# A change to a kernel

A Trainium2 kernel in raw Bass. Each change is traced through the code before it is run; then its result is given, and at the end why.

## The inputs

The reference program's inputs, by name, type and shape:

~~~text
x: float32 [4, 512, 256]
ctx_1024: float32 [4, 1024, 256]
mask_1x1xSxS2_ik0: int32 [1, 1, 512, 1024]
L0_attn_w_qkv: float32 [256, 3072]
L0_attn_w_o: float32 [1024, 256]
L0_attn_log_p: float32 [16, 1, 1]
L0_attn_log_a: float32 [16, 1, 1]
L0_attn_w1: float32 [32, 32]
L0_attn_b1: float32 [32]
L0_attn_w2: float32 [32, 16]
L0_attn_b2: float32 [16]
L0_xattn_Wq: float32 [256, 256]
L0_xattn_Wk: float32 [256, 256]
L0_xattn_Wv: float32 [256, 256]
L0_xattn_Wo: float32 [256, 256]
L0_xattn_bo: float32 [256]
L0_ffn_Wq: float32 [256, 512]
L0_ffn_Wk: float32 [256, 512]
L0_ffn_Ws: float32 [256, 40]
L0_ffn_Wd: float32 [256, 40]
L0_ffn_Wv: float32 [5, 256, 64]
L0_ffn_Wo: float32 [5, 64, 256]
L1_attn_W_qkv: float32 [768, 256]
L1_attn_W_o: float32 [256, 256]
L1_xattn_w_q: float32 [256, 256]
L1_xattn_b_q: float32 [256]
L1_xattn_w_k: float32 [256, 256]
L1_xattn_b_k: float32 [256]
L1_xattn_w_v: float32 [256, 256]
L1_xattn_b_v: float32 [256]
L1_xattn_w_o: float32 [256, 256]
L1_xattn_b_o: float32 [256]
L1_ffn_gate_w: float32 [32, 256]
L1_ffn_gate_bias: float32 [32]
L1_ffn_w_gate: float32 [32, 128, 256]
L1_ffn_w_up: float32 [32, 128, 256]
L1_ffn_w_down: float32 [32, 256, 128]
L1_ffn_sh_gate: float32 [256, 256]
L1_ffn_sh_up: float32 [256, 256]
L1_ffn_sh_down: float32 [256, 256]
~~~

## The kernel

This version passes the check below. Parts that the changes do not touch are left out, as marked.

~~~python
import itertools
import numpy as np
import concourse.bass as bass
from concourse import mybir
from contextlib import ExitStack
F32 = mybir.dt.float32
BF16 = mybir.dt.bfloat16
I32 = mybir.dt.int32
ALU = mybir.AluOpType
ACT = mybir.ActivationFunctionType
AX = mybir.AxisListType
P = 128
# ... lines 13 to 16 left out
BANK = 512
# ... lines 18 to 26 left out
def rope_pair_tables():
# ... lines 28 to 33 left out
    dims = [d for _, width in HEAD_GROUPS for d in range(HD) for _ in range(width)]
# ... lines 35 to 38 left out
    def link(self, ins):
        self.n += 1
        ins.then_inc(self.sem, 1)
        self.eng.wait_ge(self.sem, self.n)
# ... lines 43 to 65 left out
class Attn16:
    def __init__(self, name, nk, causal, masked, rope, cross):
        self.name, self.nk, self.causal, self.masked, self.rope, self.cross = name, nk, causal, masked, rope, cross
        self.nj = nk // P
        self.halves = nk // BANK
        if cross:
            self.tiles = [("k", t, f) for t in range(2) for f in range(self.halves)] + [("q", 0, 0), ("q", 1, 0)]
            self.split_order = [0, 1, 4, 2, 3, 5]
# ... lines 74 to 80 stand in the diff
        if causal:
            self.s_tiles = [(i, 0, (i + 1) * P) for i in range(NI)]
            self.units = [[j] for j in range(self.nj)]
        else:
            self.s_tiles = [(i, f * BANK, BANK) for i in range(NI) for f in range(self.halves)]
            self.units = [[2 * u, 2 * u + 1] for u in range(self.nj // 2)]
        self.half = self.nj // 2
        self.steps = 4 * self.nj + self.half
        self.ns = len(self.s_tiles)
        self.slots, self.slots_to = self.slot_order()
        self.tile_slot = {x[1:]: k for k, x in enumerate(self.slots) if x[0] == "s"}
        self.den_slot = {x[1]: k for k, x in enumerate(self.slots) if x[0] == "den"}
# ... lines 93 to 98 stand in the diff
            out.append((2 * (t // self.nj), t % self.nj))
        if t >= self.half:
            out.append((2 * ((t - self.half) // self.nj) + 1, (t - self.half) % self.nj))
        return out
    def first_step(self, m):
        return m * self.half
    def turn(self, t):
        return sum(len(self.pairs_at(x)) for x in range(t))
    def slot_order(self):
        ns, lead = self.ns, 4
        rate = 2 * ns // self.half
# ... lines 110 to 112 left out
        for t in range(self.steps + 3):
            g, r = divmod(t - self.half - self.nj - 1, self.nj)
# ... lines 115 to 118 left out
            g, r = divmod(t - self.half - self.nj - 2, self.nj)
# ... lines 120 to 123 left out
    def rows_after(self, t):
        def ready(t):
            return sum(self.tile_slot[h, self.ns - 1] < self.slots_to[t] for h in range(NH)) if t >= 0 else 0
        return range(ready(t - 1) if t > 0 else 0, ready(t))
# ... lines 128 to 134 stand in the diff
CE = Attn16("E", CTX, False, True, False, True)
CFG = {"B": CB, "D": CD, "E": CE}
QPART = [0, 0, 0, 1, 1, 2]
KPART = [0, 1, 2, 0, 1, 0]
STACKED = 16 * (len(QPART) + len(KPART))
HEAD_GROUPS = [(0, 2), (2, 2), (4, 4)]
GROUP_AT = {8 * t + first: 3 * t + gr for t in range(2) for gr, (first, _) in enumerate(HEAD_GROUPS)}
# ... lines 142 to 148 left out
EARLY = {"A": [3, 2, 1], "B": [0, 1], "C": [0, 1, 2], "D": [0, 1], "E": [0, 1]}
def decoder(nc, io, out, rounds=B):
    ctx = ExitStack()
    with ctx:
# ... lines 153 to 163 left out
        ident = sb("ident", [P, P])
# ... lines 165 to 172 left out
        half = sb("half", [P, NI])
# ... lines 174 to 184 left out
        bkE = sb("bkE", [P, 2])
# ... lines 186 to 193 left out
        w1A = sb("w1A", [P, 2, 64])
# ... lines 195 to 200 left out
        ps = ctx.enter_context(nc.psum_tensor("ps", [P, 8, BANK], F32))
# ... lines 202 to 220 left out
        next_xn = sem("next_xn")
        next_tr = sem("next_tr")
        next_T = sem("next_T")
        w_loaded = {s: sem(f"w_loaded_{s}") for s in "BCDE"}
# ... lines 225 to 231 stand in the diff
            with ExitStack() as inner:
                return fn(lambda name, shape, dt=F32: inner.enter_context(nc.sbuf_tensor(name, shape, dt)))
        NVAL = 4
        def attn16_mem(sb2):
# ... lines 236 to 245 left out
            m.update(scope(lambda sb3: dict(QP=sb3("QP", [P, 3, 2, S], BF16), KP=sb3("KP", [P, 3, 2, CTX], BF16),
                                            val=sb3("val", [P, NVAL, BANK]), rope=sb3("rope", [P, BANK]), rest=sb3("rest", [P, BANK]))))
# ... lines 248 to 250 left out
            m["PT"] = sb2("PT", [P, 2, 2, 2, BANK])
# ... lines 252 to 255 left out
        slot_of = {s: n % 2 for n, s in enumerate(ORDER)}
        def W(stage, first, cols):
            return wbuf[:, slot_of[stage], first:first + cols]
        def ln_stats(ch, rows, var, early=()):
            for i in set(range(NI)) - set(early):
                last = nc.vector.bn_stats(out=st6[:, i, :], in_=rows(i))
# ... lines 262 to 266 left out
        def ln_scaled(dve, ch, rows, powered, n, done):
# ... lines 268 to 271 left out
            for i in range(NI):
                nc.vector.tensor_scalar(xn[:, i, :], rows(i), mv[:, i, 0:1], rstd[:, i:i + 1],
                                        ALU.subtract, ALU.mult).then_inc(done, 1)
        def add_residual(stage, i, start):
            nc.tensor.matmul(y_tile(ps, stage, i), ident[:, :], x[:, i, :], start=start, stop=False, skip_group_check=(stage != "C"))
        def ln_dve(dve, ch, n, before):
            if before == "A":
# ... lines 279 to 281 left out
            rows = lambda i: y_tile(ps, before, i)
            ln_stats(ch, rows, ln_var, EARLY[before])
            ln_scaled(dve, ch, rows, ln_pow, n, ln_xn)
# ... lines 285 to 290 left out
        def ln_pool(pool, n):
            pool.wait_ge(ln_var, n + 1)
            nc.gpsimd.tensor_tensor(rstd[:, :], mv[:, :, 1], half[:, :], ALU.pow).then_inc(ln_pow, 1)
        xnTA = wbuf[:, 0, 2560:2560 + KD * S].rearrange("p (k c) -> p k c", k=KD)
        def next_pool(pool):
            pool.wait_ge(next_var, 1)
            nc.gpsimd.tensor_tensor(rstd[:, :], mv[:, :, 1], half[:, :], ALU.pow).then_inc(next_pow, 1)
        def next_pe(pe, k, bank):
# ... lines 299 to 302 left out
        def next_act(act, k, bank):
            act.wait_ge(next_tr, k + 1)
            nc.scalar.activation(xnTA[:, k, :], ps[:, bank, :], ACT.Copy).then_inc(next_T, 1)
        def keep_warm(count, bank=7):
            for _ in range(count):
                nc.tensor.matmul(ps[:, bank, :], identb[:, :], mneg[:, 0, 0:BANK], start=True, stop=True)
# ... lines 309 to 319 left out
        def a16_sp(sp, c):
            m = M16
            g = lambda n: sm[c.name, n]
            sp.dma_start(m["KS"][KR:KST, :, :].rearrange("p h n -> p (h n)").bitcast(mybir.dt.uint16), io["k_unit"].partition_broadcast(3)).then_inc(g("k_ones"), 16)
            for kind, t, gr in c.moves:
                n = S if kind == "q" else c.nk
                stack, parts, order = (m["QS"], m["QP"], QPART) if kind == "q" else (m["KS"], m["KP"], KPART)
                last = max(k for k, e in enumerate(c.split_order) if c.tiles[e][:2] == (kind, t))
                sp.wait_ge(g("split"), last + 1)
                first, width = HEAD_GROUPS[gr]
                for r, a in enumerate(order):
                    sp.dma_start(stack[HD * r:HD * (r + 1), 8 * t + first:8 * t + first + width, 0:n],
                                 parts[HD * first:HD * (first + width), a, t, 0:n]).then_inc(g(f"stack_in{3 * t + gr}"), 16)
        def a16_pool(pool, ch, c):
            vp = M16["VP"][:, 0:c.nj, :, :].rearrange("p j h d -> p (j h) d")
            ch.link(nc.gpsimd.memset(vp[:, :, HD:32], 0.0))
            nc.gpsimd.memset(vp[:, :, HD:HD + 1], 1.0).then_inc(sm[c.name, "v_zero"], 1)
        def a16_pe(pe, c, n):
            m = M16
            g = lambda s: sm[c.name, s]
            src = ctxT if c.cross else xnT
# ... lines 341 to 347 left out
            def project(e):
                kind, t, f = c.tiles[e]
                if e >= c.banks_deep:
                    pe.wait_ge(g("val"), e - c.banks_deep + 1)
# ... lines 352 to 359 left out
                last.then_inc(g("proj"), 1)
            def values(j):
                if j >= 2:
                    pe.wait_ge(g("v_up"), j - 1)
                for e in range(2):
                    jt = 2 * j + e
                    o = ps[:, 6 + j % 2, e * DM:(e + 1) * DM]
                    for k in range(KD):
                        last = nc.tensor.matmul(o, src[:, k, jt * P:(jt + 1) * P],
                                                W(c.name, wv + k * DM, DM), start=(k == 0), stop=(k == KD - 1 and not c.masked))
                    if c.masked:
                        last = nc.tensor.matmul(o, ones[:, :], bvE[0:1, :], start=False, stop=True)
                last.then_inc(g("v_mm"), 1)
# ... lines 373 to 392 left out
            pe.wait_ge(g("v_up"), c.nj // 2)
            pe.wait_ge(g("val"), len(c.tiles))
            keep_warm(WARM_STACK)
            plain = not (c.causal or c.masked)
            def scores(k):
                _, h, e = c.slots[k]
                if h in GROUP_AT and e == 0:
                    pe.wait_ge(g(f"stack_in{GROUP_AT[h]}"), STACKED)
# ... lines 401 to 406 left out
                last.then_inc(g("slot_mm"), 1)
            def den_turned(k):
# ... lines 409 to 413 left out
                last.then_inc(g("slot_mm"), 1)
            def inverse_spread(k):
# ... lines 416 to 420 left out
                last.then_inc(g("slot_mm"), 1)
            def fill(first, end):
                for k in range(first, end):
                    if k >= 2:
                        pe.wait_ge(g("slot_free"), k - 1)
# ... lines 426 to 439 left out
            def scores_t(t, x):
                k = c.turn(t) + x
                mp, j = c.pairs_at(t)[x]
                if k == 0:
                    pe.wait_ge(g("k_ones"), 16)
# ... lines 445 to 448 left out
                q0 = j * P if c.causal else 0
                for e in range(2):
                    o = ps[:, 2 + 2 * (k % 2) + e, 0:S - q0]
                    h = 2 * mp + e
                    last = nc.tensor.matmul(o, m["KS"][0:KST, h, j * P:(j + 1) * P], m["QS"][0:KST, h, q0:S],
# ... lines 454 to 456 left out
                    if c.masked:
                        last = nc.tensor.matmul(o, identb[:, :], mnegT[:, j, :], start=False, stop=True)
                last.then_inc(g("st_mm"), 1)
            def weighted(t):
                pe.wait_ge(g("exp"), c.turn(t + 1))
                for mp, j in c.pairs_at(t):
                    if j == 0 and mp >= 2:
                        pe.wait_ge(g("o_up"), mp - 1)
                    q0 = j * P if c.causal else 0
                    for e in range(2):
                        h = 2 * mp + e
                        r = 32 * (h % 4)
                        last = nc.tensor.matmul(ps[r:r + 32, 6, q0:S], m["VP"][:, j, h, :], m["PT"][:, mp % 2, j % 2, e, 0:S - q0],
# ... lines 470 to 498 left out
            pe.wait_ge(g("slot_free"), c.norm_slot[2] + 1)
# ... lines 500 to 509 left out
            pe.wait_ge(g("slot_free"), c.norm_slot[3] + 1)
# ... lines 511 to 513 left out
        def a16_act(act, c, n):
            m = M16
            g = lambda s: sm[c.name, s]
            def val(e):
                kind, t, f = c.tiles[e]
                act.wait_ge(g("proj"), e + 1)
# ... lines 520 to 525 stand in the diff
                    nc.scalar.activation(o, ps[:, c.bank(e), :], ACT.Copy).then_inc(g("val"), 1)
            def values(j):
                act.wait_ge(g("v_mm"), j + 1)
                nc.scalar.activation(m["VP"][:, 2 * j:2 * j + 2, :, 0:HD],
                                     ps[:, 6 + j % 2, :].rearrange("p (j h d) -> p j h d", j=2, d=HD), ACT.Copy).then_inc(g("v_up"), 1)
            if c.cross:
                for e in range(4):
                    val(e)
            ln_act(act, n)
            act.wait_ge(g("v_zero"), 1)
            values(0)
            if c.cross:
                for e in (4, 5):
                    val(e)
            for j in range(1, c.nj // 2):
                values(j)
            def row(h):
                act.wait_ge(g("m_mm"), h + 1)
                nc.scalar.activation(m["QS"][KR:KST, h, :], ps[KR:KST, 7, :], ACT.Copy).then_inc(g("m_row"), 1)
            def exponent(t, x):
                k = c.turn(t) + x
# ... lines 547 to 554 left out
            def gather(t):
                for mp, j in c.pairs_at(t):
                    if j == c.nj - 1:
                        act.wait_ge(g("pv"), t + 1)
                        if mp == 0:
                            for gr in GROUP_AT.values():
                                act.wait_ge(g(f"stack_in{gr}"), STACKED)
                        r = 64 * (mp % 2)
                        nc.scalar.activation(m["OT"][r:r + 64, mp // 2, :], ps[r:r + 64, 6, :], ACT.Copy).then_inc(g("o_up"), 1)
            for h in c.rows_after(0):
                row(h)
            for t in range(c.steps):
                exponent(t, 0)
                if t:
                    for h in c.rows_after(t):
                        row(h)
                if len(c.pairs_at(t)) == 2:
                    exponent(t, 1)
                if t:
                    gather(t - 1)
            gather(c.steps - 1)
# ... lines 576 to 583 stand in the diff
            for k, e in enumerate(c.split_order):
                kind, t, f = c.tiles[e]
                if c.rope:
                    dve.wait_ge(g("proj"), e + 1)
                    b0 = c.bank(e)
                    if e >= 1:
                        dve.wait_ge(g("split"), e)
                    ch.link(nc.vector.tensor_tensor(m["rope"][:, :], ps[:, b0 + 1, :], sinD[:, :], ALU.mult))
                    ch.link(nc.vector.tensor_tensor(m["val"][:, e % NVAL, :], ps[:, b0, :], cosD[:, :], ALU.mult))
                    nc.vector.tensor_tensor(m["val"][:, e % NVAL, :], m["val"][:, e % NVAL, :], m["rope"][:, :], ALU.add).then_inc(g("val"), 1)
                dve.wait_ge(g("val"), e + 1)
                if c.masked and kind == "q":
                    ch.link(nc.vector.tensor_tensor(m["val"][:, e % NVAL, :], m["val"][:, e % NVAL, :], live[:, :], ALU.mult))
# ... lines 597 to 603 stand in the diff
                if c.masked:
                    nc.vector.tensor_tensor_reduce(ps[:, k % 2, 0:w], ps[:, k % 2, 0:w], mneg[:, i, f:f + w], 1.0, NEG, ALU.add, ALU.max,
                                                   m["mx"][:, h % 2, i, f // BANK:f // BANK + 1]).then_inc(g("slot_free"), 1)
                    return
                nc.vector.tensor_reduce(m["mx"][:, h % 2, i, f // BANK:f // BANK + 1], ps[:, k % 2, 0:w], AX.X, ALU.max,
                                        negate=True).then_inc(g("slot_free"), 1)
            def negated(h):
                dve.wait_ge(g("slot_free"), c.tile_slot[h, c.ns - 1] + 1)
                if c.halves == 2:
                    ch.link(nc.vector.tensor_tensor(m["nm"][:, :], m["mx"][:, h % 2, :, 0], m["mx"][:, h % 2, :, 1], ALU.max if c.masked else ALU.min))
# ... lines 614 to 616 left out
                parts(lambda a: m["nmp"][:, h % 2, :, a], nm, m["nr"][:, :], g("m_parts"))
                dve.wait_ge(g("m_parts"), h + 1)
            for k, slot in enumerate(c.slots):
                dve.wait_ge(g("slot_mm"), k + 1)
                if slot[0] == "s":
                    maximum(k)
                    if slot[2] == c.ns - 1:
                        negated(slot[1])
                elif slot[0] == "den":
                    nc.vector.reciprocal(m["rq"][:, :, :], ps[:, k % 2, 0:4 * NI].rearrange("p (i e) -> p i e", i=NI)).then_inc(g("slot_free"), 1)
                    dve.wait_ge(g("slot_free"), k + 1)
                    if slot[1]:
                        dve.wait_ge(g("slot_mm"), c.norm_slot[slot[1] - 1] + 1)
                    nc.vector.tensor_copy(m["rqs"][:, :, :, :], spread(m["rq"][:, :, :], 3, [P, NI, 4, 32])).then_inc(g("recip"), 1)
                else:
                    gq = slot[1]
                    nc.vector.tensor_tensor(m["ON"][:, gq, :], m["OT"][:, gq, :], ps[:, k % 2, :], ALU.mult).then_inc(g("slot_free"), 1)
# ... lines 634 to 643 left out
        def named(prefix, *names):
            if prefix in STAGES:
                for n in names:
                    sm[prefix, n] = sem(f"{n}_{prefix}")
# ... lines 648 to 666 left out
        def two_of_five(ch, v, groups, one, left, best, mask):
            first_largest(ch, v, groups, mask, best)
            ch.link(nc.vector.scalar_tensor_tensor(out=left, in0=mask, scalar=NEG, in1=v, op0=ALU.mult, op1=ALU.add))
            first_largest(ch, left, groups, one, best)
            ch.link(nc.vector.tensor_tensor(mask, mask, one, ALU.add))
        CH, CW, CN = 8, 64, 5
# ... lines 673 to 709 left out
        def c_pe(pe, _, n, st):
# ... lines 711 to 724 left out
            def project(x):
                if x >= 3:
                    pe.wait_ge(g("qk_up"), x - 2)
# ... lines 728 to 732 left out
                last.then_inc(g("qk_mm"), 1)
            def scores(s):
# ... lines 735 to 738 left out
                if i == 0:
                    pe.wait_ge(g("qk_up"), 2 * q + 2)
                if s >= 2:
                    pe.wait_ge(g("exp"), 2 * (s - 1))
                for e in range(2):
                    r = CW * e
                    nc.tensor.matmul(ps[:, 2 * (s % 2) + e, :], m["qk"][r:r + CW, q, i * P:(i + 1) * P], m["qk"][r:r + CW, 4 + q, :],
                                     start=True, stop=True).then_inc(g("s_mm"), 1)
            def turn(s):
# ... lines 748 to 754 left out
            def weighted(q):
                pe.wait_ge(g("pt_up"), 2 * NI * (q + 1))
                if q <= 1:
                    pe.wait_ge(g("v_up"), NI * (q + 1))
# ... lines 759 to 778 left out
            pe.wait_ge(g("qk_up"), 8)
# ... lines 780 to 814 left out
        def c_act(act, _, n, st):
# ... lines 816 to 819 left out
            for i in range(NI):
                act.wait_ge(g("xv_mm"), i + 1)
                nc.scalar.activation(m["xv"][:, i, :], ps[:, 1 + i, 0:320], ACT.Copy).then_inc(g("xv_up"), 1)
            for x, e in enumerate(C_TILES):
                act.wait_ge(g("qk_mm"), x + 1)
                nc.scalar.activation(m["qk"][:, e, :], ps[:, 5 + x % 3, :], ACT.Copy, scale=CW ** -0.5 if e < 4 else 1.0).then_inc(g("qk_up"), 1)
            def up(s):
                q, i = divmod(s, NI)
                for e in range(2):
# ... lines 829 to 831 left out
                    nc.scalar.activation(m["PT"][:, q % 2, e, :, i * P:(i + 1) * P],
                                         ps[:, 4 + e, :].rearrange("p (j q) -> p j q", j=NI), ACT.Copy).then_inc(g("pt_up"), 1)
# ... lines 834 to 850 left out
        def mix(ch, part, i, done):
# ... lines 852 to 856 left out
            half = m["part"][:, 0:2 * w].rearrange("p (e c) -> p e c", e=2)
            val = spread(m["xv"][:, i, :].rearrange("p (e k) -> p e k", e=CN), 2, shape)
# ... lines 859 to 862 left out
            nc.vector.tensor_tensor(m["V"][:, i, h0 * CW:(h0 + nh) * CW], half[:, 0, :], by[:, 4, :], ALU.add).then_inc(sm["C", "v_up"], 1)
            ch.eng.wait_ge(sm["C", "v_up"], done)
# ... lines 865 to 880 left out
        def c_dve(dve, ch, n, st):
# ... lines 882 to 889 left out
            def masked(s):
# ... lines 891 to 898 left out
            def maximum(s):
                for e in range(2):
                    x = 2 * s + e
                    dve.wait_ge(g("s_mm"), x + 1)
# ... lines 903 to 1063 left out
        def f_act(act, _, n, st):
# ... lines 1065 to 1068 left out
            for e in range(NE + NSH):
                if e in F_NEXT_T:
                    next_act(act, e - F_NEXT_T[0], 4 + e % 2)
                if e == NSH:
                    act.wait_ge(g("ct_mm"), 1)
                    nc.scalar.activation(m["cT"][:, :], ps[0:96, 5, :], ACT.Copy).then_inc(g("ct_up"), 1)
# ... lines 1075 to 1078 left out
        def f_dve(dve, ch, n, st):
            m = MF
            g = lambda s: sm["F", s]
            def gate():
# ... lines 1083 to 1111 left out
                ch.link(nc.vector.tensor_tensor(f2("rest"), f2("mb"), m["cp"][:, :, 0, :], ALU.subtract))
                ch.link(nc.vector.tensor_copy(m["cp"][:, :, 1, :], f2("rest")))
                nc.vector.tensor_tensor(m["cp"][:, :, 2, :], f2("rest"), m["cp"][:, :, 1, :], ALU.subtract).then_inc(g("comb"), 1)
# ... lines 1115 to 1135 left out
        EXTRA["F"] = dict(pe=f_pe, act=f_act, dve=f_dve, pool=lambda pool, *_: next_pool(pool), sp=f_sp)
        AH, AW = 16, 64
        AQ, AU = 16, 8
        A_TI = list(range(NI))[::-1]
        SA_R = [4, 2, 1, 1]
        CH_R = [8, 4, 4, 4]
        CHUNKS = [(i, r) for i in A_TI for r in range(0, AQ, CH_R[i])]
        NCHUNK = len(CHUNKS)
# ... lines 1144 to 1149 stand in the diff
        KT_A = AH * AW // P
        AC = 3 * AH * AW
        TRI_L = [(i + 1) * P for i in range(NI)]
        def a1_mem(sb2):
            return dict(V=sb2("a_V", [P, NI, AH * AW]), X=sb2("a_X", [P, 16 * S]), Y=sb2("a_Y", [P, NI * AQ * P]),
                        fin=sb2("a_fin", [P, 4, CH_MAX]), nm=sb2("a_nm", [P, 4, AQ]), den=sb2("a_den", [P, 4, AQ]))
        M2 = scope(a1_mem)
        spare = wbuf[:, 1, :]
        M2["wo"] = spare[:, 0:KT_A * DM].rearrange("p (t c) -> p t c", t=KT_A)
        M2["OT"] = spare[:, KT_A * DM:KT_A * (DM + P)].rearrange("p (t c) -> p t c", t=KT_A)
        M2["qk"] = M2["X"][:, :].rearrange("p (e c) -> p e c", e=16)
        M2["hid"] = [M2["X"][:, k * 4 * BANK:(k + 1) * 4 * BANK].rearrange("p (g c) -> p g c", g=4) for k in range(2)]
        M2["w"] = M2["Y"][:, 0:KD * AC].rearrange("p (k c) -> p k c", k=KD)
        M2["x"] = M2["Y"][:, KD * AC:KD * AC + NI * DM].rearrange("p (i c) -> p i c", i=NI)
        even = M2["Y"][:, :].rearrange("p (j q c) -> p j q c", j=NI, q=AQ)
        odd = M2["X"][:, 8 * BANK:16 * BANK].rearrange("p (j q c) -> p j q c", j=2, q=AQ)
        third = ctxT[:, :, :].rearrange("p k (q c) -> p (k q) c", c=P)
        M2["PT"] = {(i, j): even[:, j] if i % 2 else (odd[:, j] if j < 2 else third) for i in range(NI) for j in range(i + 1)}
        M2["rot"] = M2["fin"][:, 0, :].rearrange("p (a b c) -> p a b c", a=2, b=2)
        M2["Ss"] = [M2["fin"][:, 3, 0:4 * TRI_L[0]], M2["fin"][:, 3, 512:512 + 4 * TRI_L[1]], M2["fin"][:, 2, 0:4 * TRI_L[2]],
                    M2["fin"][:, 1, 0:4 * TRI_L[3]]]
        M1 = M2
        def chunk(n):
            i, r = CHUNKS[n]
            return i, r, CH_R[i], (i + 1) * P
        A_UNITS = [(n, q) for n, (i, _) in enumerate(CHUNKS) for q in range(0, CH_R[i], 2 * SA_R[i])]
        NU = len(A_UNITS)
        FIRST = [min(k for k in range(NU) if A_UNITS[k][0] == n) for n in range(NCHUNK)] + [NU, NU + 1, NU + 2]
        LAST = [f - 1 for f in FIRST[1:NCHUNK + 1]]
        A_TURNS = [[(q, j) for q in range(0, CH_R[i], 4) for j in range(i + 1)] for i, _ in CHUNKS]
        ROWS_TO = [sum(CH_R[i] for i, _ in CHUNKS[:n]) for n in range(NCHUNK + 1)]
        TILE_END = {i: max(n for n in range(NCHUNK) if CHUNKS[n][0] == i) for i in range(NI)}
        V_HEADS = [4, 2, 1, 1]
        VALUES_AT = [[0, 0], [0, 0, 1, 1], [0, 0, 1, 1, 2, 2, 3, 3], [0, 1, 2, 3, 4, 4, 5, 5]]
        def turn_banks():
            after = [[] for _ in range(NU + 4)]
            for c in range(NCHUNK):
                units = range(FIRST[c + 2], FIRST[c + 3])
                n = len(A_TURNS[c])
                for k in range(n):
                    after[units[k * len(units) // n]].append(("turn", c, k))
                i = CHUNKS[c][0]
                if TILE_END[i] == c:
                    at = [units[-1] + 1 + d for d in VALUES_AT[i]]
                    for v, u in enumerate(at):
                        after[u].append(("values", i, v))
                    after[at[-1] + 1].append(("out", i, 0))
# ... lines 1197 to 1202 stand in the diff
        kt_act = ctx.enter_context(nc.semaphore("kt_act"))
        kt_dve = ctx.enter_context(nc.semaphore("kt_dve"))
        first_loaded = ctx.enter_context(nc.semaphore("first_loaded"))
        def load_ctx(sp, b):
            sp.dma_start(ctxT[:, :, :], io["ctxT"][bass.ds(b, 1), :, :].rearrange("o (k p) j -> p (o k) j", p=P)).then_inc(ctx_loaded, 16)
        def a_sp(sp, b, n, st):
            g = lambda s: sm["A", s]
            def store(hq, k):
                i = A_TI[k]
                L = (i + 1) * P
                sp.wait_ge(g("s_up"), NI * hq + k + 1)
                rows = sk[i].rearrange("(u h) (q j) -> h q u j", u=AU, q=AQ)
                for hh in range(4):
                    sp.dma_start(rows[4 * hq + hh], M2["Ss"][i][:, hh * L:(hh + 1) * L]).then_inc(g(f"out{i}"), 16)
            def stored(i):
# ... lines 1218 to 1224 stand in the diff
            store(NI - 1, 0)
            store(NI - 1, 1)
            stored(3)
            load(0)
            load(1)
            store(NI - 1, 2)
            stored(2)
            load(2)
            store(NI - 1, 3)
            stored(1)
            stored(0)
            load(3)
            for c in range(4, NCHUNK):
                sp.wait_ge(g("bank_mm"), BANK_OF["turn", c - 4, len(A_TURNS[c - 4]) - 1] + 1)
                load(c)
            sp.wait_ge(g("bank_mm"), BANK_OF["values", 2, len(VALUES_AT[2]) - 1] + 1)
            load_ctx(sp, b)
        def a_pe(pe, _, n, st):
            g = lambda s: sm["A", s]
            m = M2
            HW = AH * AW
            def project(e):
                if e >= 4:
                    pe.wait_ge(g("rope"), e // 2 - 1)
                grp, r = divmod(e, 4)
                kind, hf = divmod(r, 2)
                col = kind * HW + (2 * grp + hf) * P
# ... lines 1252 to 1254 left out
                last.then_inc(g("qk_mm"), 1)
            def values(e):
                if e < 4:
                    pe.wait_ge(g("rope"), 7 + e // 2)
                else:
                    pe.wait_ge(g("v_up"), e - 3)
                i, f = divmod(e, 2)
                for k in range(KD):
                    last = nc.tensor.matmul(ps[:, 4 + e % 4, :], xnTA[:, k, i * P:(i + 1) * P],
                                            m["w"][:, k, 2 * HW + f * BANK:2 * HW + (f + 1) * BANK], start=(k == 0), stop=(k == KD - 1))
                last.then_inc(g("v_mm"), 1)
            def scores(hq, k):
                i = A_TI[k]
                if k == 0:
                    pe.wait_ge(g("qk_up"), 2 * (hq + 1))
                if hq or k:
                    pe.wait_ge(g("s_up"), NI * hq + k)
# ... lines 1272 to 1275 left out
                                                m["qk"][r:r + 32, 4 * hq + 2 + hf, 0:(i + 1) * P], start=(hf == 0), stop=(hf == 1),
                                                tile_position=(r, 0))
                last.then_inc(g("s_mm"), 1)
            def up(k):
# ... lines 1280 to 1287 stand in the diff
                    rows = slice(32 * e, 32 * e + 32)
                    for b in range(2):
                        first = (q0 + b * R) * L
                        nc.tensor.matmul(ps[64 * b:64 * b + 64, A_UP + e, 0:R * L], w1A[rows, 0, :], m["fin"][rows, c % 4, first:first + R * L],
                                         start=True, stop=False, tile_position=(32 * e, 64 * b), skip_group_check=True)
                for q in range(R):
                    for e in range(4):
                        rows = slice(32 * e, 32 * e + 32)
                        for b in range(2):
                            t0 = BACK - i * P - AU * (r + q0 + b * R + q)
                            last = nc.tensor.matmul(ps[64 * b:64 * b + 64, A_UP + e, q * L:(q + 1) * L], w1A[rows, 1, :], kerA[rows, t0:t0 + L],
                                                    start=False, stop=True, tile_position=(32 * e, 64 * b), skip_group_check=True)
                last.then_inc(g("w1"), 1)
            def down(k):
                c, _ = A_UNITS[k]
                i, _, _, L = chunk(c)
                w = SA_R[i] * L
                pe.wait_ge(g("gelu"), k + 1)
                if k:
                    pe.wait_ge(g("mixed"), 2 * k)
                for e in range(4):
                    for b in range(2):
                        rows = slice(64 * b, 64 * b + 64)
                        last = nc.tensor.matmul(ps[32 * e:32 * e + 32, A_DOWN + b, 0:w], w2A[rows, :], m["hid"][k % 2][rows, e, 0:w],
                                                start=True, stop=True, tile_position=(64 * b, 32 * e))
                last.then_inc(g("w2"), 1)
            def turn(y, c, k):
                _, _, _, L = chunk(c)
                q0, j = A_TURNS[c][k]
                if k == 0:
                    pe.wait_ge(g("prob"), c + 1)
                for q in range(4):
                    last = nc.tensor.transpose(ps[:, A_TURN + y % 2, q * P:(q + 1) * P],
                                               m["fin"][:, c % 4, (q0 + q) * L + j * P:(q0 + q) * L + (j + 1) * P], ident[:, :])
                last.then_inc(g("bank_mm"), 1)
            def weighted(y, i, v):
                pe.wait_ge(g("bank_up"), BANK_OF["turn", TILE_END[i], len(A_TURNS[TILE_END[i]]) - 1] + 1)
                for t, j, e in itertools.product(range(V_HEADS[i]), range(i + 1), range(2)):
                    h, r = 2 * (V_HEADS[i] * v + t) + e, AW * e
                    rhs = m["PT"][i, j].rearrange("p q (u h) -> p h q u", h=AH)[:, h]
                    o = ps[r:r + AW, A_TURN + y % 2, t * P:(t + 1) * P].rearrange("p (q u) -> p q u", u=AU)
                    last = nc.tensor.matmul(o, m["V"][:, j, h * AW:(h + 1) * AW], rhs, start=(j == 0), stop=(j == i), tile_position=(0, r))
                last.then_inc(g("bank_mm"), 1)
            def out_product(y, i):
                pe.wait_ge(g("bank_up"), BANK_OF["values", i, len(VALUES_AT[i]) - 1] + 1)
                for t in range(KT_A):
                    last = nc.tensor.matmul(ps[:, A_TURN + y % 2, 0:DM], m["OT"][:, t, :], m["wo"][:, t, :], start=(t == 0), stop=(t == KT_A - 1))
                last.then_inc(g("bank_mm"), 1)
            for e in range(8):
                project(e)
            for hq in range(NI):
                for k in range(NI):
                    scores(hq, k)
                    if hq < 2:
# ... lines 1342 to 1351 stand in the diff
                else:
                    if k + 1 < NU:
                        up(k + 1)
                    if k < NU:
                        down(k)
                for y in range(BANKS_TO[k], BANKS_TO[k + 1]):
# ... lines 1358 to 1360 left out
                    if what == "turn":
                        turn(y, a, b)
                    elif what == "values":
# ... lines 1364 to 1366 left out
        def a_act(act, _, n, st):
            g = lambda s: sm["A", s]
            m = M2
            for hq in range(NI):
                for k in range(NI):
                    i = A_TI[k]
                    L = (i + 1) * P
                    act.wait_ge(g("s_mm"), NI * hq + k + 1)
                    if hq:
                        act.wait_ge(g(f"out{i}"), 16 * 4 * hq)
                    nc.scalar.activation(m["Ss"][i].rearrange("p (h l) -> p h l", h=4), ps[:, 0:4, 0:L], ACT.Copy,
                                         scale=AW ** -0.5).then_inc(g("s_up"), 1)
                    if hq >= 2:
                        e = NI * (hq - 2) + k
                        act.wait_ge(g("v_mm"), e + 1)
                        nc.scalar.activation(m["V"][:, e // 2, (e % 2) * BANK:(e % 2 + 1) * BANK], ps[:, 4 + e % 4, :], ACT.Copy).then_inc(g("v_up"), 1)
            def weights(c):
                _, _, R, L = chunk(c)
                act.wait_ge(g("negm"), c + 1)
                for q in range(R):
                    row = m["fin"][:, c % 4, q * L:(q + 1) * L]
                    nc.scalar.activation(row, row, ACT.Exp, bias=m["nm"][:, c % 4, q:q + 1],
                                         accum_out=m["den"][:, c % 4, q:q + 1]).then_inc(g("exp"), 1)
            for k in range(NU):
                c, _ = A_UNITS[k]
                i, _, _, L = chunk(c)
                w = SA_R[i] * L
                act.wait_ge(g("w1"), k + 1)
                if k >= 2:
                    act.wait_ge(g("w2"), k - 1)
                nc.scalar.activation(m["hid"][k % 2][:, :, 0:w], ps[:, A_UP:A_UP + 4, 0:w], ACT.Gelu, bias=b1A[:, 0:1]).then_inc(g("gelu"), 1)
                if k == LAST[c] and c:
                    weights(c - 1)
            weights(NCHUNK - 1)
        def a_dve(dve, ch, n, st):
            g = lambda s: sm["A", s]
            m = M2
            for r in range(8):
# ... lines 1405 to 1407 left out
                dve.wait_ge(g("qk_mm"), 2 * r + 2)
                if r >= 2:
                    dve.wait_ge(g("qk_up"), r - 1)
# ... lines 1411 to 1413 left out
                nc.vector.tensor_tensor(t2, x1, sinA[:, :], ALU.mult).then_inc(g("rope"), 1)
                dve.wait_ge(g("rope"), r + 1)
                nc.vector.tensor_tensor(o1, o1, t1, ALU.subtract)
                nc.vector.tensor_tensor(o2, o2, t2, ALU.add).then_inc(g("qk_up"), 1)
            dve.wait_ge(x_stored, 16)
            ch.link(nc.vector.tensor_copy(x[:, :, :], m["x"]))
            def refined(k):
                c, q0 = A_UNITS[k]
                i, r, _, L = chunk(c)
                R, slot = SA_R[i], c % 4
                dve.wait_ge(g("w2"), k + 1)
                for b in range(2):
                    first = q0 + b * R
                    rows = m["fin"][:, slot, first * L:(first + R) * L]
                    nc.vector.tensor_tensor(rows, rows, ps[:, A_DOWN + b, 0:R * L], ALU.add).then_inc(g("mixed"), 1)
                for b in range(2):
                    dve.wait_ge(g("mixed"), 2 * k + b + 1)
                    for q in range(q0 + b * R, q0 + b * R + R):
                        row = m["fin"][:, slot, q * L:(q + 1) * L]
                        t0 = BACK - i * P - AU * (r + q)
                        last = nc.vector.tensor_tensor_reduce(row, row, biasA[:, t0:t0 + L], 1.0, NEG, ALU.add, ALU.max, m["nm"][:, slot, q:q + 1])
                if k == LAST[c]:
                    ch.link(last)
                    nm = m["nm"][:, slot, 0:CH_R[i]]
                    nc.vector.tensor_scalar(nm, nm, -1.0, None, ALU.mult).then_inc(g("negm"), 1)
            def normal(c):
                _, _, R, L = chunk(c)
                slot = c % 4
                dve.wait_ge(g("exp"), ROWS_TO[c + 1])
                ch.link(nc.vector.reciprocal(m["den"][:, slot, 0:R], m["den"][:, slot, 0:R]))
                for q in range(R):
                    row = m["fin"][:, slot, q * L:(q + 1) * L]
                    last = nc.vector.tensor_scalar(row, row, m["den"][:, slot, q:q + 1], None, ALU.mult)
                last.then_inc(g("prob"), 1)
            for k in range(NU + 4):
                if k < NU:
                    refined(k)
                if k in LAST[1:]:
                    normal(LAST.index(k) - 1)
                if k == NU:
                    normal(NCHUNK - 1)
                for y in range(BANKS_TO[k], BANKS_TO[k + 1]):
                    what, a, b = A_BANKS[y]
                    bank = ps[:, A_TURN + y % 2, :]
                    dve.wait_ge(g("bank_mm"), y + 1)
                    if what == "turn":
                        q, j = A_TURNS[a][b]
                        first = CHUNKS[a][1] + q
                        nc.vector.tensor_copy(m["PT"][CHUNKS[a][0], j][:, first:first + 4, :], bank.rearrange("p (q c) -> p q c", q=4)).then_inc(g("bank_up"), 1)
                    elif what == "values":
                        nt = V_HEADS[a]
                        nc.vector.tensor_copy(m["OT"][:, nt * b:nt * b + nt, :], bank[:, 0:nt * P].rearrange("p (t q) -> p t q", t=nt)).then_inc(g("bank_up"), 1)
                    else:
                        nc.vector.tensor_tensor(x[:, a, :], x[:, a, :], bank[:, 0:DM], ALU.add).then_inc(g("bank_up"), 1)
                        dve.wait_ge(g("bank_up"), y + 1)
                        if a in EARLY["A"]:
                            ch.link(nc.vector.bn_stats(out=st6[:, a, :], in_=x[:, a, :]))
            dve.wait_ge(g("bank_up"), len(A_BANKS))
        EXTRA["A"] = dict(pe=a_pe, act=a_act, dve=a_dve, pool=lambda *_: None, sp=a_sp)
# ... lines 1473 to 1482 left out
        def more_sp(sp):
            sp.dma_start(gateW[:, :, :], io["gateW"].rearrange("(k p) e -> p k e", p=P)).then_inc(setup_loaded, 16)
            sp.dma_start(gateB[:, :], io["gateB"].partition_broadcast(P)).then_inc(x_stored, 16)
            sp.dma_start(w1A[:, :, :], io["w1A"].rearrange("p (a c) -> p a c", a=2)).then_inc(setup_loaded, 16)
# ... lines 1487 to 1492 left out
            def link(ins):
                n[0] += 1
                ins.then_inc(kt_dve, 1)
                dve.wait_ge(kt_dve, n[0])
# ... lines 1497 to 1507 left out
        def more_act(act):
# ... lines 1509 to 1512 left out
            nc.scalar.activation(m["la"][:, :], m["la"][:, :], ACT.Ln, bias=1.0).then_inc(kt_act, 1)
            act.wait_ge(kt_dve, 4)
            nc.scalar.activation(m["kt"][:, :], m["dist"][:, :], ACT.Ln, bias=1.0, scale=m["r"][:, 1:2]).then_inc(kt_act, 1)
# ... lines 1516 to 1525 left out
        SETUP_MORE.update(sp=more_sp, pool=more_pool, dve=more_dve, act=more_act)
# ... lines 1527 to 1538 left out
        def setup_pool(pool):
            nc.gpsimd.memset(half[:, :], -0.5)
            for t in (ident, selden, SU["cf"][:, 0, :], SU["cf"][:, 1, :]):
                nc.gpsimd.memset(t[:, :] if t is ident or t is selden else t, 0.0).then_inc(setup_pool_sem, 1)
# ... lines 1543 to 1553 left out
        def setup_vector(dve):
# ... lines 1555 to 1570 left out
            for i in range(NI):
                nc.vector.tensor_scalar(SU["dg"][:, i * P:(i + 1) * P], ident[:, :], livec[:, i:i + 1], None, ALU.mult).then_inc(setup_dve, 1)
# ... lines 1573 to 1580 left out
        def setup_scalar(act):
            act.wait_ge(setup_pe_sem, 1)
            nc.scalar.activation(live[:, :], ps[:, 0, :], ACT.Copy).then_inc(setup_act, 1)
# ... lines 1584 to 1589 left out
        def _(sp):
# ... lines 1591 to 1597 left out
            with sp.Fori(0, rounds) as b:
                if ORDER:
                    load_weights(sp, ORDER[0])
                for n, s in enumerate(STAGES):
# ... lines 1602 to 1610 left out
                    if s == "B":
                        clear_all(sp, [sem_b for (stage, _), sem_b in sm.items() if stage == "B"])
# ... lines 1613 to 1616 left out
        def _(pool):
# ... lines 1618 to 1635 left out
        def _(act):
# ... lines 1637 to 1654 left out
        def _(dve):
# ... lines 1656 to 1675 left out
        def _(pe):
# ... lines 1677 to 1775 left out
~~~

## The check

Each version is built for the chip and then run in the instruction-level simulator with its race detector on. The run must end, and the outputs must be finite and agree with the reference within bounds. A version can fail by a data race, a semaphore race, a deadlock, NaN or inf, wrong values, a read of memory that it has not written, or a refusal by the build. The simulator fills memory that was never written with NaN and refuses most reads of bytes that still belong to an earlier tile.

## Change 1, to the kernel above

~~~diff
--- before.py
+++ after.py
@@ -74,7 +74,7 @@
         else:
             self.tiles = [(kind, t, 0) for t in range(2) for kind in "kq"]
             self.split_order = [0, 1, 2, 3]
-        self.moves = [(kind, t, gr) for t in range(2) for kind, gr in (("k", 0), ("k", 1), ("q", 0), ("q", 1), ("k", 2), ("q", 2))]
+        self.moves = [(kind, t, gr) for t in range(2) for kind, gr in (("k", 0), ("q", 0), ("k", 1), ("q", 1), ("k", 2), ("q", 2))]
         self.step = 2 if rope else 1
         self.s_banks = [0, 1]
         self.banks_deep = 4 if cross else 6 // self.step
@@ -93,6 +93,8 @@
         self.norm_slot = {x[1]: k for k, x in enumerate(self.slots) if x[0] == "norm"}
     def bank(self, e):
         return 2 + e % 4 if self.cross else self.step * e % 6
+    def cast_by_act(self, kind):
+        return self.cross and (kind == "k" or not self.masked)
     def pairs_at(self, t):
         out = []
         if t < 4 * self.nj:
@@ -128,7 +130,7 @@
 NH = 16
 HD = 16
 NE, NSH = 32, 2
-WARM_LN, WARM_T, WARM_STACK = 22, 6, 8
+WARM_LN, WARM_T, WARM_STACK = 22, 6, 3
 NRING = 6
 CB = Attn16("B", CTX, False, False, False, True)
 CD = Attn16("D", S, True, False, True, False)
@@ -225,7 +227,7 @@
         sm = {}
         for c in CFG:
             if c in STAGES:
-                for n in ("proj", "val", "split", "v_mm", "v_up", "v_zero", "k_ones", *(f"stack_in{gr}" for gr in GROUP_AT.values()), "slot_mm", "slot_free",
+                for n in ("proj", "cast", "val", "split", "v_mm", "v_up", "v_zero", "k_ones", *(f"stack_in{gr}" for gr in GROUP_AT.values()), "slot_mm", "slot_free",
                           "m_parts", "m_mm", "m_row", "st_mm", "exp", "pv", "o_up", "recip", "y_mm"):
                     sm[c, n] = sm["B", n] if c == "D" and "B" in STAGES else sem(f"{n}_{c}")
         def scope(fn):
@@ -520,6 +522,12 @@
                 if e >= NVAL:
                     act.wait_ge(g("split"), e - NVAL + 1)
                 o = m["val"][:, e % NVAL, :]
+                if c.cast_by_act(kind):
+                    top = m["QP"][:, 0, t, :] if kind == "q" else m["KP"][:, 0, t, f * BANK:(f + 1) * BANK]
+                    if c.masked:
+                        nc.scalar.activation(top, ps[:, c.bank(e), :], ACT.Identity, bias=bkE[:, t:t + 1]).then_inc(g("cast"), 1)
+                    else:
+                        nc.scalar.activation(top, ps[:, c.bank(e), :], ACT.Copy).then_inc(g("cast"), 1)
                 if c.masked:
                     nc.scalar.activation(o, ps[:, c.bank(e), :], ACT.Identity, bias=(bqE if kind == "q" else bkE)[:, t:t + 1]).then_inc(g("val"), 1)
                 else:
@@ -576,8 +584,9 @@
         def a16_dve(dve, ch, c):
             m = M16
             g = lambda s: sm[c.name, s]
-            def parts(dst, src, rest, last_sem):
-                ch.link(nc.vector.tensor_copy(dst(0), src))
+            def parts(dst, src, rest, last_sem, cast=False):
+                if not cast:
+                    ch.link(nc.vector.tensor_copy(dst(0), src))
                 ch.link(nc.vector.tensor_tensor(rest, src, dst(0), ALU.subtract))
                 ch.link(nc.vector.tensor_copy(dst(1), rest))
                 nc.vector.tensor_tensor(dst(2), rest, dst(1), ALU.subtract).then_inc(last_sem, 1)
@@ -597,7 +606,9 @@
                 if k >= 1:
                     dve.wait_ge(g("split"), k)
                 dst = (lambda a: m["QP"][:, a, t, :]) if kind == "q" else (lambda a: m["KP"][:, a, t, f * BANK:(f + 1) * BANK])
-                parts(dst, m["val"][:, e % NVAL, :], m["rest"][:, :], g("split"))
+                if c.cast_by_act(kind):
+                    dve.wait_ge(g("cast"), e + 1)
+                parts(dst, m["val"][:, e % NVAL, :], m["rest"][:, :], g("split"), c.cast_by_act(kind))
             def maximum(k):
                 _, h, e = c.slots[k]
                 i, f, w = c.s_tiles[e]
@@ -1144,6 +1155,7 @@
         CH_MAX = max(CH_R[i] * (i + 1) * P for i in range(NI))
         BACK = 504
         A_UP, A_DOWN, A_TURN = 0, 4, 6
+        WARM_EXP, WARM_LOAD = 9, 14
         sk = [nc.dram_tensor(f"scores{i}", (AU * AH, AQ * (i + 1) * P), F32, kind="Internal").ap() for i in range(NI)]
         named("A", "rope", "qk_mm", "qk_up", "s_mm", "s_up", "v_mm", "v_up", "out0", "out1", "out2", "out3", "fin0", "fin1", "fin2", "fin3",
               "w1", "gelu", "w2", "mixed", "negm", "exp", "prob", "bank_mm", "bank_up")
@@ -1197,6 +1209,7 @@
             order = [u for us in after for u in us]
             return order, [sum(len(us) for us in after[:n]) for n in range(NU + 5)]
         DOWN_FIRST = [FIRST[c + 1] - 1 for c in range(NCHUNK - 1) if FIRST[c + 1] == LAST[c + 1]]
+        EXP_GAPS = [LAST[c] + 1 for c in range(1, NCHUNK - 1)]
         A_BANKS, BANKS_TO = turn_banks()
         BANK_OF = {u: k for k, u in enumerate(A_BANKS)}
         kt_ready = ctx.enter_context(nc.semaphore("kt_ready"))
@@ -1218,7 +1231,10 @@
                 sp.wait_ge(g(f"out{i}"), 16 * AH)
             def load(c):
                 i, r, R, L = chunk(c)
-                sp.dma_start(M2["fin"][:, c % 4, 0:R * L], sk[i][:, r * L:(r + R) * L]).then_inc(g(f"fin{c % 4}"), 16)
+                for n in range(2 if c == 0 else 1):
+                    w = R * L // (2 if c == 0 else 1)
+                    sp.dma_start(M2["fin"][:, c % 4, n * w:(n + 1) * w],
+                                 sk[i][:, r * L + n * w:r * L + (n + 1) * w]).then_inc(g(f"fin{c % 4}"), 16)
             for hq in range(NI - 1):
                 for k in range(NI):
                     store(hq, k)
@@ -1280,8 +1296,12 @@
                 c, q0 = A_UNITS[k]
                 i, r, _, L = chunk(c)
                 R = SA_R[i]
-                if k == FIRST[c]:
-                    pe.wait_ge(g(f"fin{c % 4}"), 16 * (c // 4 + 1))
+                if k == 0:
+                    pe.wait_ge(g("fin0"), 16)
+                elif k == 1:
+                    pe.wait_ge(g("fin0"), 32)
+                elif k == FIRST[c]:
+                    pe.wait_ge(g(f"fin{c % 4}"), 16 * (c // 4 + 1 + (c % 4 == 0)))
                 if k:
                     pe.wait_ge(g("gelu"), k)
                 for e in range(4):
@@ -1342,10 +1362,15 @@
                         project(8 + NI * hq + k)
                     else:
                         values(NI * (hq - 2) + k)
+            pe.wait_ge(g("v_up"), 5)
+            keep_warm(WARM_LOAD, bank=A_DOWN)
             pe.wait_ge(g("s_up"), 4 * NI)
             up(0)
             pe.wait_ge(g("v_up"), 8)
             for k in range(NU + 4):
+                if k in EXP_GAPS:
+                    pe.wait_ge(g("mixed"), 2 * k)
+                    keep_warm(WARM_EXP, bank=A_DOWN)
                 if k in DOWN_FIRST:
                     down(k)
                     up(k + 1)
~~~

### Trace

1. Hunks in order.
- `self.moves`: permutes SP's stacking DMAs (`q` group 0 now before `k` group 1). It touches KS, QS and `stack_in*`.
- `cast_by_act`: new predicate, true for all tiles of B and the k tiles of E.
- `WARM_STACK` 8 to 3: fewer dummy matmuls into bank 7.
- New semaphore `cast`, one each for B and E, with D sharing B's.
- `val(e)`: ACT writes part 0 of QP/KP from PSUM, then `val`.
- `parts`: the DVE copy is skipped when `cast`; DVE waits on `cast`.
- `WARM_EXP`, `WARM_LOAD`, `EXP_GAPS`: dummy matmuls into bank 4.
- `load(0)`: two DMAs on `fin0`; the waits in `up` are recounted.

2. Moves. For a cross stage `split_order` is [0,1,4,2,3,5], so t=0 k waits `split` 2 and q waits 3; t=1 k waits 5 and q waits 6. The new sequence of waits for t=0 is 2,3,2,3,2,3. Splits come from DVE, which does not wait for SP there. Each group still gets 6 q plus 6 k DMAs, 192 = `STACKED`, and `scores` waits for all of it. This closes on the `STACKED` wait.

3. Cast counts. ACT runs `val(0..3)` before `ln_act`, then `val(4)`, `val(5)`. In B all six increment `cast`, so tile e is count e+1. In E only e=0..3 are cast, again e+1, and q does not wait. DVE at k=2, e=4 in B waits `cast` 5 and `val` 5, both reached by `val(4)`, whose own wait is `split` 1, met by e=0. No cycle.

4. Cast values. For E the k cast uses `bkE[:, t:t + 1]`, the same bias as the `val` line when kind is k; the `live` product applies to q only, which is not cast by ACT. `rest` = val minus the stored bf16 top, so any rounding of top is absorbed by the next parts. Operands are PSUM fp32 in, SBUF bf16 out on ScalarE, which is legal. Shapes are 512 columns on both sides: `f * BANK:(f + 1) * BANK` for k, S for q.

5. Could the early cast overwrite older bytes? QP, KP and `val` lie in one scope, and PT is allocated after it, so PT may share their bytes. ACT waits `proj`, which PE issues after the earlier stage's matmuls, and matmuls complete in program order. On the ACT side, D's `gather` waits `pv` and every `stack_in`, so D's DMAs out of QP/KP have landed too. From A to B, PE's `out_product` waits `bank_up` for the last values, so DVE's copies into A's buffers are over. The exact layout is in left-out lines, but no unordered access shows.

6. Bank reuse: `project` waits `val`, incremented by the second activation on the same bank. ScalarE is strict FIFO, so the cast read precedes it. Closed.

7. `keep_warm(WARM_LOAD, bank=A_DOWN)` writes bank 4. `values(e)` uses bank 4+e%4: e=0 and e=4 use bank 4. `pe.wait_ge(g("v_up"), 5)` means ACT has evacuated e=4. Banks 5 to 7 with e=5..7 are untouched. ACT's path to `v_up` 5 needs `s_mm` 13 and `out3` 192, already issued by PE and SP; no cycle. The writers of `identb` and `mneg` are in left-out lines, so their first-use order is not visible here.

8. `EXP_GAPS`. At iteration k, downs 0..k-1 have been issued. `mixed` 2k needs refined(k-1), which needs `w2` k, hence down(k-1), already issued. Could DVE be stuck earlier, in `normal` at iteration k-2? That needs ACT's `weights`, behind gelu(k-2), whose `up(k-2)` is issued. Turn banks of DVE iterations below k-1 were issued in the same PE iterations. So the wait is reachable. After it, DVE no longer reads bank 4, and the following down(k) starts its groups with start=True. This place holds.

9. Load of chunk 0. `CHUNKS[0]` is i=3, r=0; R=4, L=512, so R*L=2048 and w=1024. The two DMAs write `fin[:, 0, 0:1024]` and `fin[:, 0, 1024:2048]`. `A_UNITS` of chunk 0 are q0=0 and q0=2 (`SA_R[3]` is 1, step 2). Unit 0 reads rows 0 and 1, columns 0:1024; unit 1 reads 1024:2048. The halves match the units.

10. Counts: chunk 0 adds 32 to `fin0`. Chunk 4 is slot 0 and waits 16*(1+1+1)=48, which is 32+16. Chunk 8 waits 64. Chunk 1 waits `fin1` 16; chunk 5 waits 32. Totals agree.

11. Question: does `fin0` >= 16 prove that the first half has landed? SP issues both with no wait between them:
`sp.dma_start(M2["fin"][:, c % 4, n * w:(n + 1) * w], ...).then_inc(g(f"fin{c % 4}"), 16)`.
Both are in flight on the same semaphore while PE stands at `pe.wait_ge(g("fin0"), 16)` before `up(0)`. The Trainium skill's DMA page says a DMA's 16 increments come one each from up to 16 SDMA engines finishing independently, and that with two DMAs in flight on one semaphore the wait for the first can pass through the second's early increments. For example, fourteen engines finish DMA 0 and two of these also finish DMA 1: count 16, with two engines' share of DMA 0 still missing.

12. Does anything order them? Sharing the SP queue does not: the same page denies FIFO completion per issuing engine. `stored(3)` precedes both, and `load(1)` follows with its own semaphore. No wait separates n=0 from n=1. PE's `s_up` wait concerns the score evacuations only. The `fin0` 32 wait comes at `up(1)`, after `up(0)` has read columns 0:1024. Elsewhere loads into one `fin` semaphore are kept apart: `load(4)` follows a `bank_mm` wait on turn 0, itself behind unit processing that waited for the earlier loads. So this intermediate value is the one wait that different increments can satisfy.

13. Weighing. Casts, moves, warm matmuls and totals close on printed waits. The finding is the wait of 16 on `fin0` while two unordered DMAs each add 16 to it. It is structural, present on every schedule: the wait may be met by increments of either DMA. The resulting read of `fin` in `up(0)` would be a data race as a consequence, but the wait is the first thing a detector would meet. Forecast: a semaphore race on `fin0`. The residual doubt is whether the detector treats same-queue DMAs as finishing in order.

Verdict before the run: it fails with a semaphore race (chance of passing: 21 in 100).

### Result

The version failed with a semaphore race.

~~~text
SemaphoreRace: PE (I-5035) waits for semaphore $229 fin0_A >= 16, which can be met by SP (I-174) (incremented it to 16) and also by SP (I-175) (incremented it to 32): on hardware the wait may pass after either.
~~~

## Trying a fix

Step 11 of the trace found it: I-174 and I-175 are the two DMAs of `load(0)`, both adding 16 to `fin0_A`, so PE's wait for 16 can count either. The second half needs its own semaphore; an SP wait between the halves would serialize the split load.

~~~diff
--- before.py
+++ after.py
@@ -1159,5 +1159,5 @@
         sk = [nc.dram_tensor(f"scores{i}", (AU * AH, AQ * (i + 1) * P), F32, kind="Internal").ap() for i in range(NI)]
         named("A", "rope", "qk_mm", "qk_up", "s_mm", "s_up", "v_mm", "v_up", "out0", "out1", "out2", "out3", "fin0", "fin1", "fin2", "fin3",
-              "w1", "gelu", "w2", "mixed", "negm", "exp", "prob", "bank_mm", "bank_up")
+              "fin0b", "w1", "gelu", "w2", "mixed", "negm", "exp", "prob", "bank_mm", "bank_up")
         KT_A = AH * AW // P
         AC = 3 * AH * AW
@@ -1232,8 +1232,8 @@
             def load(c):
                 i, r, R, L = chunk(c)
-                for n in range(2 if c == 0 else 1):
+                for n, landed in enumerate(("fin0", "fin0b") if c == 0 else (f"fin{c % 4}",)):
                     w = R * L // (2 if c == 0 else 1)
                     sp.dma_start(M2["fin"][:, c % 4, n * w:(n + 1) * w],
-                                 sk[i][:, r * L + n * w:r * L + (n + 1) * w]).then_inc(g(f"fin{c % 4}"), 16)
+                                 sk[i][:, r * L + n * w:r * L + (n + 1) * w]).then_inc(g(landed), 16)
             for hq in range(NI - 1):
                 for k in range(NI):
@@ -1300,7 +1300,7 @@
                     pe.wait_ge(g("fin0"), 16)
                 elif k == 1:
-                    pe.wait_ge(g("fin0"), 32)
+                    pe.wait_ge(g("fin0b"), 16)
                 elif k == FIRST[c]:
-                    pe.wait_ge(g(f"fin{c % 4}"), 16 * (c // 4 + 1 + (c % 4 == 0)))
+                    pe.wait_ge(g(f"fin{c % 4}"), 16 * (c // 4 + 1))
                 if k:
                     pe.wait_ge(g("gelu"), k)
~~~

Each half now has one DMA behind its wait for 16. Chunks 4, 8 and 12 wait for 32, 48 and 64 on `fin0`, matching one load each. The added semaphore must fit the semaphore budget and be cleared each round; left-out code likely clears stage A's names as it does B's. The early casts into QP and KP could still hide a second fault. Neither risk looks large. Chance of passing: 84 in 100.

The patched version passed the check.

The run confirms that the patched version has neither this semaphore race nor a second fault that the check finds; it was not run on a chip. It cures the fault: both halves stay in flight, no wait is added, and nothing of the change is given up. The forecast guessed at left-out lines for the clearing of `fin0b`. The casts, moves and warm matmuls ran only together, so none is proven alone. The printed lines show no other place to mend.

## Why change 1 failed

The deciding rule is the check's: where a wait counts a DMA's increment, an increment that it does not count must be ordered after the wait or after the increments that it counts. Here the wait for 16 counts one DMA of `load(0)`, and the other is ordered after neither. The Trainium skill's DMA page backs it, as step 11 of the trace sets out. Before the change one DMA loaded chunk 0, so 16 on `fin0` meant all of it.

A chip could be harmed: `up(0)` could read bytes that have not landed, as the DMA page measured on trn2 for such shared semaphores.

The trace in hindsight. The forecast of the trace was right. Step 11 decided it, with step 12 ruling out an order from the SP queue. The example recounts: 14 + 2 = 16 with two engines' share missing. The totals of step 10 hold for the failing version: 32 + 16 = 48 for chunk 4, 64 for chunk 8, 32 for chunk 5. Step 5 rested on left-out lines for the layout, and step 7 for the writers of `identb` and `mneg`. The result settles the doubt of step 13: for a wait on a semaphore that both raise, the checker does not take the increments of two DMAs of one queue, with no wait between them, as coming in order. The patched version keeps the casts, the moves and the bank 4 warm matmuls as they were, and the check found nothing in them.

To carry over. When one DMA is split in two so that a consumer can start on the first half, check whether both halves increment the same semaphore: an intermediate count does not say which half has landed, even on one queue, so two halves in flight together need a semaphore each. One semaphore is enough where every wait is for the full count of both, or where the second DMA is ordered after the first has landed or after the wait on the first.
